# A change to a kernel

A Trainium2 kernel in raw Bass for eight cores. Each change is traced through the code before it is run; then its result is given, and at the end why.

## The inputs

From the reference program:

~~~python
kernel_name = 'mk_seq_preln_d1_jaxref_2048_846929'
def setup_inputs(seed: int = 0):
    np.random.seed(seed)
    _w = jnp.asarray
    def _L0_attn_setup():
        import jax, jax.numpy as jnp
        import numpy as np
        B, T, D, S = (4, 4096, 2048, 2048)
        EPS = 1e-05
        def _rmsnorm(x, w, eps):
            var = jnp.mean(jnp.square(x), axis=-1, keepdims=True)
            return x * jax.lax.rsqrt(var + eps) * w
        def _linear_scan(f, z):
            def step(h, fz):
                f_t, z_t = fz
                h = f_t * h + z_t
                return (h, h)
            h0 = jnp.zeros((f.shape[0], f.shape[2]), dtype=f.dtype)
            fT = jnp.swapaxes(f, 0, 1)
            zT = jnp.swapaxes(z, 0, 1)
            _, hs = jax.lax.scan(step, h0, (fT, zT))
            return jnp.swapaxes(hs, 0, 1)
        key = jax.random.key(seed)
        ks = jax.random.split(key, 10)
        sd = 1.0 / np.sqrt(D)
        ss = 1.0 / np.sqrt(S)
        return {'x': jax.random.normal(ks[0], (B, T, D), dtype=jnp.float32), 'rms_w': jnp.ones((D,), dtype=jnp.float32), 'Wf_w': jax.random.uniform(ks[1], (S, D), minval=-sd, maxval=sd, dtype=jnp.float32), 'Wf_b': jax.random.uniform(ks[2], (S,), minval=-sd, maxval=sd, dtype=jnp.float32), 'Wzg_w': jax.random.uniform(ks[3], (S, D), minval=-sd, maxval=sd, dtype=jnp.float32), 'Wz_w': jax.random.uniform(ks[4], (S, D), minval=-sd, maxval=sd, dtype=jnp.float32), 'Wga_w': jax.random.uniform(ks[5], (S, D), minval=-sd, maxval=sd, dtype=jnp.float32), 'Wgb_w': jax.random.uniform(ks[6], (S, D), minval=-sd, maxval=sd, dtype=jnp.float32), 'Wout_w': jax.random.uniform(ks[7], (D, S), minval=-ss, maxval=ss, dtype=jnp.float32), 'Wout_b': jax.random.uniform(ks[8], (D,), minval=-ss, maxval=ss, dtype=jnp.float32)}
    _L0_attn_in = _L0_attn_setup()
    def _L0_ffn_setup():
        import jax, jax.numpy as jnp
        import numpy as np
        TOPK = 2
        key = jax.random.key(seed)
        ks = jax.random.split(key, 6)
        B, T, H, S, r, ad = (2, 4096, 2048, 32, 16, 32)
        h = jax.random.normal(ks[0], (B, T, H), dtype=jnp.float32)
        Wr = jax.random.normal(ks[1], (S, H), dtype=jnp.float32) * 0.02
        U = jax.random.normal(ks[2], (S, H, r), dtype=jnp.float32) * 0.02
        V = jax.random.normal(ks[3], (S, r, H), dtype=jnp.float32) * 0.02
        attr = jax.random.normal(ks[4], (S, ad), dtype=jnp.float32) * 0.02
        Wa = jax.random.normal(ks[5], (1, ad), dtype=jnp.float32) * 0.02
        return {'h': h, 'Wr': Wr, 'U': U, 'V': V, 'attr': attr, 'Wa': Wa}
    _L0_ffn_in = _L0_ffn_setup()
    _d = {
        "L0_attn_x": _L0_attn_in["x"],
        "L0_attn_rms_w": _L0_attn_in["rms_w"],
        "L0_attn_Wf_w": _L0_attn_in["Wf_w"],
        "L0_attn_Wf_b": _L0_attn_in["Wf_b"],
        "L0_attn_Wzg_w": _L0_attn_in["Wzg_w"],
        "L0_attn_Wz_w": _L0_attn_in["Wz_w"],
        "L0_attn_Wga_w": _L0_attn_in["Wga_w"],
        "L0_attn_Wgb_w": _L0_attn_in["Wgb_w"],
        "L0_attn_Wout_w": _L0_attn_in["Wout_w"],
        "L0_attn_Wout_b": _L0_attn_in["Wout_b"],
        "L0_ffn_Wr": _L0_ffn_in["Wr"],
        "L0_ffn_U": _L0_ffn_in["U"],
        "L0_ffn_V": _L0_ffn_in["V"],
        "L0_ffn_attr": _L0_ffn_in["attr"],
        "L0_ffn_Wa": _L0_ffn_in["Wa"],
    }
    _x0 = _d["L0_attn_x"]
    _d["L0_attn_x"] = jax.random.normal(jax.random.fold_in(jax.random.key(seed), 1), (8, 2048, 2048), dtype=_x0.dtype)
    del _x0
    return _d
~~~

## The kernel

This version passes the check below. Parts that the changes do not touch are left out, as marked.

~~~python
import numpy as np
from contextlib import ExitStack
import concourse.bass as bass
import concourse.mybir as mybir
from concourse.bass_utils import run_bass_kernel_spmd
F32 = mybir.dt.float32
BF16 = mybir.dt.bfloat16
AF = mybir.ActivationFunctionType
ALU = mybir.AluOpType
AX = mybir.AxisListType
EPS = 1e-5
D = T = S = 2048
NE, R, AD = 32, 16, 32
KD = 16
NC = 16
NJ = 8
H = 512
GA, GB, ZG, Z, F = range(5)
A11, S3, A12, A22, S1, S2, S4 = range(7)
B11, T4, B21, B22, T1, T2, T3 = range(7)
BANK_A, BANK_D, BANK_B, BANK_C = range(4)
PRODUCTS = (("P1", A11, B11, BANK_A), ("P6", S2, T2, BANK_D), ("P7", S3, T3, BANK_B),
            ("P5", S1, T1, BANK_C), ("P2", A12, B21, BANK_A), ("P4", A22, T4, BANK_B),
            ("P3", S4, B22, BANK_C))
BANK_OF = {"11": BANK_A, "22": BANK_D, "21": BANK_B, "12": BANK_C}
STEPS = [(p, b, sc) for p, b in ((GA, 0), (GB, 0), (GA, 1), (GB, 1), (ZG, 0), (ZG, 1), (Z, 0), (Z, 1), (F, 0), (F, 1))
         for sc in range(2)]
NS = len(STEPS)
GROUPS = [(0, p, 1) for p in range(5)]
GROUPS += [(j, p, i) for j in range(1, NJ)
           for p, i in ((GA, 0), (GA, 1), (GB, 0), (GB, 1), (ZG, 0), (ZG, 1), (Z, 0), (F, 0), (Z, 1), (F, 1))]
NG = len(GROUPS)
WHEN = {key: g for g, key in enumerate(GROUPS)}
SET_OF = [5 + g if j == 0 else 5 * j + 5 + p for g, (j, p, i) in enumerate(GROUPS)]
NSET = SET_OF[-1] + 1
FIRST = {m: SET_OF.index(m) for m in range(5, NSET)}
LAST = {m: NG - 1 - SET_OF[::-1].index(m) for m in range(5, NSET)}
SUMS_IN = {FIRST[m] - (1 if m <= 10 or m % 5 == F else 2): m for m in range(6, NSET)}
def v_bank(c, n):
    return n if c >= NC - 3 else (4, 5, 6, 4)[n]
def step_bank(h):
    return 2 * ((h // 2) % 2) + h % 2
def base_of(g):
    return 4 * ((g + 1) % 2)
def quarter(step):
    return str(step[1] + 1) + str(step[2] + 1)
BY_DMA = 8
TR_BEHIND = {1: (4,), 3: (5, 6, 7), 5: (8,), 6: (9,), 7: (10,), 8: (11,), 10: (12,), 11: (13,), 13: (14,), 14: (15,)}
STATS_IN = {4: 9, 5: 10, 6: 11, 7: 12, 8: 13, 9: 14, 10: 15}
def tr_bank(c):
    return (4, 6, 0, 2)[c] if c < 4 else 4 + 2 * (c % 2)
QUARTERS = (B11, B21, T4, B22)
WEIGHTS_BEHIND = (3, 4, 7)
class Signal:
    def __init__(self, sem, known, step=1):
        self.sem, self.known, self.step = sem, known, step
        self.n = 0
        self.table = {}
    def mark(self, *key):
        self.n += self.step
        self.table[key] = self.n
        return self.step
    def at(self, *key):
        return self.known[key] if self.known else self.step
def build_program():
    return emit_program(emit_program({})[1])[0]
def emit_program(tables):
    nc = bass.Bass("TRN2", target_bir_lowering=False)
    x_h = nc.dram_tensor("x", [T, D], F32, kind="ExternalInput")
    wp_h = nc.dram_tensor("wp", [5 * NJ * 128, 4096], F32, kind="ExternalInput")
    wo_h = nc.dram_tensor("wo", [4 * 128, KD * 512], F32, kind="ExternalInput")
    u_h = nc.dram_tensor("u", [128, KD * 512], F32, kind="ExternalInput")
    v_h = nc.dram_tensor("v", [128, 4 * D], F32, kind="ExternalInput")
    wr_h = nc.dram_tensor("wr", [128, KD * NE], F32, kind="ExternalInput")
    rmsfb_h = nc.dram_tensor("rmsfb", [128, 2 * KD], F32, kind="ExternalInput")
    woutb_h = nc.dram_tensor("woutb", [1, D], F32, kind="ExternalInput")
    attwa_h = nc.dram_tensor("attwa", [AD, NE + 128], F32, kind="ExternalInput")
    id_h = nc.dram_tensor("idm", [128, 128], F32, kind="ExternalInput")
    out_h = nc.dram_tensor("out", [T, D], F32, kind="ExternalOutput")
    wob_h = nc.dram_tensor("wob", [4 * 128, KD * 512], BF16, kind="Internal")
    ub_h = nc.dram_tensor("ub", [128, KD * 512], BF16, kind="Internal")
    vb_h = nc.dram_tensor("vb", [128, 4 * D], BF16, kind="Internal")
    gs_h = nc.dram_tensor("gs", [8 * 128, 14 * 256], BF16, kind="Internal")
    es = ExitStack()
    E = es.enter_context
    aop = E(nc.sbuf_tensor("aop", [128, 2 * 7 * 8 * H], BF16))
    wset = E(nc.sbuf_tensor("wset", [128, 3 * 7 * 1024], BF16))
    cu = E(nc.sbuf_tensor("cu", [128, 6 * H], F32))
    sg = E(nc.sbuf_tensor("sg", [128, 2 * 2 * 1024], BF16))
    og = E(nc.sbuf_tensor("og", [128, 2 * 2 * 1024], BF16))
    zb = E(nc.sbuf_tensor("zb", [128, 2 * 2 * 1024], BF16))
    fh = E(nc.sbuf_tensor("fh", [128, 4 * 1024], BF16))
    idbf = E(nc.sbuf_tensor("idbf", [128, 128], BF16))
    rmsfb = E(nc.sbuf_tensor("rmsfb_s", [128, 2 * KD], F32))
    wr_sb = E(nc.sbuf_tensor("wr_sb", [128, KD * NE], BF16))
    attwa = E(nc.sbuf_tensor("attwa_s", [AD, NE + 128], F32))
    bout3 = E(nc.sbuf_tensor("bout3", [128, 512], F32))
    awb = E(nc.sbuf_tensor("awb", [128, NE], F32))
    s0 = E(nc.sbuf_tensor("s0", [128, 2], BF16))
    stats = E(nc.sbuf_tensor("stats", [128, 2 * 24], F32))
    lnp = E(nc.sbuf_tensor("lnp", [128, NC * 12], F32))
    l2 = E(nc.sbuf_tensor("l2", [128, 2 * 8], F32))
    rt = E(nc.sbuf_tensor("rt", [128, 2 * 16], F32))
    top8 = E(nc.sbuf_tensor("top8", [128, 2 * 8], F32))
    zap = E(nc.sbuf_tensor("zap", [128, 2 * NE], F32))
    msk = E(nc.sbuf_tensor("msk", [128, 2 * NE], F32))
    pexp = E(nc.sbuf_tensor("pexp", [128, 2 * NE], F32))
    g0 = E(nc.sbuf_tensor("g0", [128, 2 * NE], F32))
    junk = E(nc.sbuf_tensor("junk", [128, 2 * NE], F32))
    ps = [E(nc.psum_tensor(f"ps{i}", [128, 512], F32)) for i in range(8)]
    rmsw, wfb = rmsfb[:, 0:KD], rmsfb[:, KD:2 * KD]
    def a_op(i, op):
        return aop[:, (i * 7 + op) * 8 * H:(i * 7 + op + 1) * 8 * H]
    def w_op(m, op):
        return wset[:, ((m % 3) * 7 + op) * 1024:((m % 3) * 7 + op + 1) * 1024]
    def c_u(g, k):
        return cu[:, ((g % 2) * 3 + k) * H:((g % 2) * 3 + k + 1) * H]
    def block_of(buf, i, q):
        off = (i * 2 + int(q[1]) - 1) * 1024 + (int(q[0]) - 1) * H
        return buf[:, off:off + H]
    def state_of(buf, i, b):
        return buf[:, (i * 2 + b) * 1024:(i * 2 + b + 1) * 1024]
    def fb_of(q):
        off = (int(q[1]) - 1) * 1024 + (int(q[0]) - 1) * H
        return fh[:, off:off + H]
    xin0 = [a_op(i, op).bitcast(F32) for i in range(2) for op in (S1, S2, S4)]
    xn0 = [sg[:, 2048:4096], og[:, 2048:4096], zb[:, 2048:4096]]
    wstage = [a_op(1, op).bitcast(F32) for op in (A11, A12, S3, A22)] + [cu[:, 0:2048], fh[:].bitcast(F32)]
    aop0 = aop[:, 0:7 * 8 * H]
    aop1 = aop[:, 7 * 8 * H:14 * 8 * H]
# ... lines 131 to 146 left out
    def signal(name, step=1):
        signals[name] = Signal(E(nc.semaphore(name)), tables.get(name, {}), step)
        return signals[name]
    xt_ld = [signal(f"xt_ld{b}", 16) for b in range(3)]
    rms_ld = signal("rms_ld", 16)
# ... lines 152 to 154 left out
    x_ld = [signal(f"x_ld{b}", 16) for b in range(6)]
    st_ld = [signal(f"st_ld{b}", 16) for b in range(6)]
    w_ld = [signal(f"w_ld{s}", 16) for s in range(3)]
    cast_st = signal("cast_st", 16)
# ... lines 159 to 167 left out
    pe_aw = signal("pe_aw")
    pe_tr = signal("pe_tr")
    pe_prod = signal("pe_prod")
    pe_wout = signal("pe_wout")
# ... lines 172 to 178 left out
    act_ev = signal("act_ev")
# ... lines 180 to 183 left out
    act_route = signal("act_route")
    dve_init = signal("dve_init")
    dve_ln = signal("dve_ln")
    dve_ev = signal("dve_ev")
    dve_ssum = signal("dve_ssum")
    dve_tsum = signal("dve_tsum")
    dve_u = signal("dve_u")
    dve_gate = signal("dve_gate")
    dve_x1 = signal("dve_x1")
    dve_ln2 = signal("dve_ln2")
    dve_route = signal("dve_route")
    dve_out = signal("dve_out")
    def pool_program(e):
        def load_w(m):
            if m in (3, 4, 5, 6, 7):
                e.wait_ge(pe_prod.sem, pe_prod.at("step", m - 3, 1, 1))
            elif m >= 8:
                e.wait_ge(pe_prod.sem, pe_prod.at(LAST[m - 3], "P3"))
            n = m if m < 5 else m - 5
            e.dma_start(out=wset[:, (m % 3) * 7168:(m % 3) * 7168 + 4096],
                        in_=wp_h[n * 128:(n + 1) * 128, :]).then_inc(w_ld[m % 3].sem, w_ld[m % 3].mark(m))
        def xn_of(c):
            w = lnp[:, c * 12:(c + 1) * 12]
            e.wait_ge(x_ld[c % 6].sem, x_ld[c % 6].at(c))
            e.wait_ge(act_ln.sem, act_ln.at("shift", c))
            if c >= BY_DMA + 3:
                e.wait_ge(xt_ld[c % 3].sem, xt_ld[c % 3].at(c - 3, 1))
            elif c >= 3:
                e.wait_ge(pe_tr.sem, pe_tr.at(c - 3))
            e.tensor_scalar(xn0[c % 3], xin0[c % 6], w[:, 7:8], w[:, 10:11], ALU.mult, ALU.add
                            ).then_inc(pool_xn.sem, pool_xn.mark(c))
        def cast_w(m, q):
            half = QUARTERS[q] // 2
            e.wait_ge(st_ld[2 * m + half].sem, st_ld[2 * m + half].at(m, half))
            e.tensor_copy(w_op(m, QUARTERS[q]), wstage[2 * m + half][:, (QUARTERS[q] % 2) * 1024:(QUARTERS[q] % 2 + 1) * 1024]
                          ).then_inc(pool_w.sem, pool_w.mark(m, q))
        e.dma_start(out=idbf[:], in_=id_h[:, :]).then_inc(idbf_ld.sem, idbf_ld.mark("all"))
        for c in range(NC):
            xn_of(c)
            if c in WEIGHTS_BEHIND:
                for q in range(4):
                    cast_w(WEIGHTS_BEHIND.index(c), q)
            if c in (11, 13):
                load_w(c // 2 - 2)
        for m in range(5, NSET):
            load_w(m)
            if m == 8:
                e.dma_start(out=wr_sb[:], in_=wr_h[:, :]).then_inc(wr_ld.sem, wr_ld.mark("all"))
            if 12 <= m < 28 and m % 4 == 0:
                q = (m - 12) // 4
                e.dma_start(out=wob_h[q * 128:(q + 1) * 128, :], in_=wo_h[q * 128:(q + 1) * 128, :]
                            ).then_inc(cast_st.sem, cast_st.mark("wo", q))
            if m == 28:
                e.dma_start(out=ub_h[:, :], in_=u_h[:, :]).then_inc(cast_st.sem, cast_st.mark("u"))
            if m == 32:
                e.dma_start(out=vb_h[:, :], in_=v_h[:, :]).then_inc(cast_st.sem, cast_st.mark("all"))
    def sync_program(e):
        def load_x(c):
            if c >= 6:
                e.wait_ge(pool_xn.sem, pool_xn.at(c - 6))
            e.dma_start(out=xin0[c % 6], in_=x_h[c * 128:(c + 1) * 128, :]
                        ).then_inc(x_ld[c % 6].sem, x_ld[c % 6].mark(c))
        def transpose_by_dma(c):
            e.wait_ge(pool_xn.sem, pool_xn.at(c))
            i, half, t0 = c // 8, (c // 4) % 2, (c % 4) * 128
            for kh in range(2):
                dst = a_op(i, (A11, A12, S3, A22)[2 * half + kh]).rearrange("p (k t) -> p k t", k=8)
                e.dma_start_transpose(out=dst[:, :, t0:t0 + 128], in_=xn0[c % 3][:, kh * 1024:(kh + 1) * 1024]
                                      ).then_inc(xt_ld[c % 3].sem, xt_ld[c % 3].mark(c, kh))
        for c in range(NC):
            load_x(c)
            if c >= 14:
                transpose_by_dma(c - 6)
            if c in WEIGHTS_BEHIND:
                m = WEIGHTS_BEHIND.index(c)
                for half in range(2):
                    e.dma_start(out=wstage[2 * m + half], in_=wp_h[m * 128:(m + 1) * 128, half * 2048:(half + 1) * 2048]
                                ).then_inc(st_ld[2 * m + half].sem, st_ld[2 * m + half].mark(m, half))
        for c in range(10, NC):
            transpose_by_dma(c)
        gs_v = gs_h.ap().rearrange("(q p) (k t) -> p q k t", p=128, t=256)
        for j in range(NJ - 1):
            for i in range(2):
                for b in range(2):
                    e.wait_ge(dve_gate.sem, dve_gate.at(j, i, "gated", b))
                    e.dma_start(out=gs_v[:, 4 * i:4 * i + 4, 2 * j + b, :],
                                in_=state_of(og, i, b).rearrange("p (q t) -> p q t", q=4)
                                ).then_inc(g_st[2 * i + b].sem, g_st[2 * i + b].mark(j))
        for b in range(2):
            e.wait_ge(g_st[b].sem, g_st[b].at(NJ - 2))
        e.wait_ge(pe_prod.sem, pe_prod.at(LAST[NSET - 3], "P3"))
        load_g(e, 0)
        e.dma_start(out=wset[:, 3584:6656].bitcast(F32), in_=woutb_h[:, 0:1536].to_broadcast([128, 1536])
                    ).then_inc(b_ld.sem, b_ld.mark("012"))
        e.dma_start(out=bout[3], in_=woutb_h[:, 1536:2048].to_broadcast([128, 512])
                    ).then_inc(b_ld.sem, b_ld.mark("all"))
        e.wait_ge(pe_prod.sem, pe_prod.at(LAST[NSET - 2], "P3"))
        load_x2(e, 0)
        e.wait_ge(pe_prod.sem, pe_prod.at(NG - 1, "P3"))
        e.dma_start(out=wo_sb[3], in_=wob_h[384:512, :]).then_inc(wo_ld[3].sem, wo_ld[3].mark("all"))
        e.dma_start(out=u_sb, in_=ub_h[:, :]).then_inc(uv_ld[0].sem, uv_ld[0].mark("all"))
        e.wait_ge(dve_gate.sem, dve_gate.at(NJ - 1, 1, "gated", 1))
        load_x2(e, 1)
        load_g(e, 1)
        def h2t_dma(c):
            e.wait_ge(act_ln2.sem, act_ln2.at("h2", c))
            e.wait_ge(dve_ln2.sem, dve_ln2.at("h2", c))
            if c >= 2:
                e.wait_ge(pe_route.sem, pe_route.at(c - 2, "hu"))
            e.dma_start_transpose(out=h2t[c % 2].rearrange("p (k t) -> p k t", k=KD), in_=h2[c % 2]
                                  ).then_inc(h2t_ld[c % 2].sem, h2t_ld[c % 2].mark(c))
        def gut_dma(c):
            e.wait_ge(dve_route.sem, dve_route.at(c, "gu"))
            if c >= 2:
                e.wait_ge(pe_v.sem, pe_v.at(c - 2, 3))
            e.dma_start_transpose(out=gut[c % 2].rearrange("p (k t) -> p k t", k=4), in_=gu[c % 2]
                                  ).then_inc(gut_ld[c % 2].sem, gut_ld[c % 2].mark(c))
# ... lines 301 to 313 left out
                    for b in range(2, 4):
                        e.wait_ge(g_st[b].sem, g_st[b].at(NJ - 2))
                load_g(e, c // 2 + 2)
            if c >= 2:
                store_out(e, c - 2)
        store_out(e, NC - 2)
        for n in range(4):
            e.wait_ge(dve_out.sem, dve_out.at(NC - 1, n))
            e.dma_start(out=out_h[(NC - 1) * 128:NC * 128, n * 512:(n + 1) * 512],
                        in_=x1[(NC - 1) % 4][:, n * 512:(n + 1) * 512]
                        ).then_inc(out_st[(NC - 1) % 4].sem, out_st[(NC - 1) % 4].mark(NC - 1))
        for c in range(NC - 4, NC):
            e.wait_ge(out_st[c % 4].sem, out_st[c % 4].at(c))
    def load_x2(e, c):
        e.dma_start(out=xin2[c % 2], in_=x_h[c * 128:(c + 1) * 128, :]
                    ).then_inc(x2_ld[c % 2].sem, x2_ld[c % 2].mark(c))
    def load_g(e, q):
        e.dma_start(out=gin[q % 2], in_=gs_h[q * 128:(q + 1) * 128, :]
                    ).then_inc(g_ld[q % 2].sem, g_ld[q % 2].mark(q))
    def store_out(e, c):
        e.wait_ge(dve_out.sem, dve_out.at(c, 3))
        e.dma_start(out=out_h[c * 128:(c + 1) * 128, :], in_=x1[c % 4]
                    ).then_inc(out_st[c % 4].sem, out_st[c % 4].mark(c))
    def wait_evac(e, c):
        e.wait_ge(dve_ev.sem, dve_ev.at(c))
        if c < BY_DMA:
            e.wait_ge(act_ev.sem, act_ev.at(c, KD - 1))
    def tensor_program(e):
        def transpose_x(c):
            e.wait_ge(pool_xn.sem, pool_xn.at(c))
            if c >= 4:
                wait_evac(e, c - 2 if c >= 6 else c - 4)
            for k in range(KD):
                ins = e.transpose(psb[tr_bank(c) + k // 8][:, (k % 8) * 128:(k % 8 + 1) * 128],
                                  xn0[c % 3][:, k * 128:(k + 1) * 128], idbf[:])
            ins.then_inc(pe_tr.sem, pe_tr.mark(c))
        def step(h):
            p, b, sc = STEPS[h]
            if b == 0 and p < 3:
                e.wait_ge(pool_w.sem, pool_w.at(p, 2 * sc + 1))
            elif b == 0 and sc == 0:
                e.wait_ge(w_ld[p % 3].sem, w_ld[p % 3].at(p))
            if h >= 4:
                free(0, STEPS[h - 4][0], 0, quarter(STEPS[h - 4]))
            out = ps[step_bank(h)][:]
            for k in range(KD):
                if h in (0, 4) and k % 8 == 0:
                    for c in range(h, h + 4):
                        if k == 0:
                            e.wait_ge(dve_ev.sem, dve_ev.at(c))
                        else:
                            e.wait_ge(act_ev.sem, act_ev.at(c, KD - 1))
                ins = e.matmul(out, w_op(p, ((B11, T4), (B21, B22))[k // 8][sc])[:, (k % 8) * 128:(k % 8 + 1) * 128],
                               a_op(0, ((A11, A12), (S3, A22))[b][k // 8])[:, (k % 8) * H:(k % 8 + 1) * H],
                               start=(k == 0), stop=(k == KD - 1))
            ins.then_inc(pe_prod.sem, pe_prod.mark("step", p, b, sc))
        def product(g, name, op, wop, bank):
            j, p, i = GROUPS[g]
            m = SET_OF[g]
            out = ps[base_of(g) + bank][:]
            for kk in range(8):
                ins = e.matmul(out, w_op(m, wop)[:, kk * 128:(kk + 1) * 128],
                               a_op(i, op)[:, kk * H:(kk + 1) * H],
                               start=(kk == 0 and name in ("P1", "P6", "P7", "P5")), stop=(kk == 7),
                               skip_group_check=True)
            ins.then_inc(pe_prod.sem, pe_prod.mark(g, name))
        def free(j, p, i, q):
            if p in (GA, ZG, F):
                e.wait_ge(act_gate.sem, act_gate.at(j, p, i, q))
            else:
                e.wait_ge(dve_gate.sem, dve_gate.at(j, p, i, q))
        def bank_free(g, q):
            if g == 1:
                h = NS - 4 + BANK_OF[q]
                free(0, STEPS[h][0], 0, quarter(STEPS[h]))
            elif g >= 2:
                free(*GROUPS[g - 2], q)
        e.wait_ge(idbf_ld.sem, idbf_ld.at("all"))
        for c in range(4):
            transpose_x(c)
        for h in range(NS):
            step(h)
            if h == 17:
                e.wait_ge(att_ld.sem, att_ld.at("all"))
                wait_evac(e, NC - 1)
                e.matmul(ps[7][:, 0:NE], attwa[:, NE:NE + 128], attwa[:, 0:NE], start=True, stop=True
                         ).then_inc(pe_aw.sem, pe_aw.mark("all"))
            for c in TR_BEHIND.get(h, ()):
                if c < BY_DMA:
                    transpose_x(c)
        for g in range(NG):
            j, p, i = GROUPS[g]
            m = SET_OF[g]
            for name, op, wop, bank in PRODUCTS:
                if name == "P1":
                    e.wait_ge(w_ld[m % 3].sem, w_ld[m % 3].at(m))
                    if g == 0:
                        wait_evac(e, NC - 2)
                        wait_evac(e, NC - 1)
                    bank_free(g, "11")
                elif name == "P6":
                    e.wait_ge(dve_tsum.sem, dve_tsum.at(m, "T2"))
                    if g in (0, 5):
                        e.wait_ge(dve_ssum.sem, dve_ssum.at(i, "S2"))
                    bank_free(g, "22")
                elif name == "P7":
                    e.wait_ge(dve_tsum.sem, dve_tsum.at(m, "T3"))
                    if g in (0, 5):
                        e.wait_ge(dve_ssum.sem, dve_ssum.at(i, "S3"))
                    bank_free(g, "21")
                elif name == "P5":
                    if g == 0:
                        e.wait_ge(act_aw.sem, act_aw.at("all"))
                    bank_free(g, "12")
                elif name == "P2":
                    e.wait_ge(act_c1.sem, act_c1.at(g))
                elif name == "P4":
                    e.wait_ge(dve_tsum.sem, dve_tsum.at(m, "T4"))
                    e.wait_ge(dve_u.sem, dve_u.at(g, "u3"))
                elif name == "P3":
                    if g in (0, 5):
                        e.wait_ge(dve_ssum.sem, dve_ssum.at(i, "S4"))
# ... lines 436 to 438 left out
        def transpose_gu(c):
            e.wait_ge(dve_route.sem, dve_route.at(c, "gu"))
            for k in range(4):
                ins = e.transpose(gut_ps[:, k * 128:(k + 1) * 128], gu[c % 2][:, k * 128:(k + 1) * 128], idbf[:])
            ins.then_inc(pe_route.sem, pe_route.mark(c, "gut"))
        def v_of(c, ns):
            if c < NC - 3:
                e.wait_ge(gut_ld[c % 2].sem, gut_ld[c % 2].at(c))
            else:
                e.wait_ge(act_route.sem, act_route.at(c, "gut"))
            for n in ns:
                if c == NC - 3:
                    e.wait_ge(dve_x1.sem, dve_x1.at(NC - 1, n))
                elif c > NC - 3:
                    e.wait_ge(dve_out.sem, dve_out.at(c - 1, n))
                elif n == 3:
                    e.wait_ge(dve_out.sem, dve_out.at(c, 0))
                for k in range(4):
# ... lines 457 to 460 left out
        def transpose_h2(c):
            e.wait_ge(act_ln2.sem, act_ln2.at("h2", c))
            e.wait_ge(dve_ln2.sem, dve_ln2.at("h2", c))
            e.wait_ge(dve_out.sem, dve_out.at(NC - 4, 3))
            for k in range(KD):
                ins = e.transpose(psb[4 + k // 8][:, (k % 8) * 128:(k % 8 + 1) * 128],
                                  h2[c % 2][:, k * 128:(k + 1) * 128], idbf[:])
            ins.then_inc(pe_h2t.sem, pe_h2t.mark(c))
        def scores_and_u(c):
            if c < NC - 2:
                e.wait_ge(h2t_ld[c % 2].sem, h2t_ld[c % 2].at(c))
            else:
                if c == NC - 2:
                    e.wait_ge(act_route.sem, act_route.at(NC - 3, "gut"))
# ... lines 475 to 518 left out
    def wout(e, c, n):
# ... lines 520 to 525 left out
        for k in range(KD):
            if k == KD - 2 and n == 0 and c in (0, 8):
                e.wait_ge(dve_gate.sem, dve_gate.at(NJ - 1, c // 8, "gated", 1))
            if k < KD - 2:
                tokens = gt[:, k * 256 + (c % 2) * 128:k * 256 + (c % 2 + 1) * 128]
            else:
                tokens = state_of(og, c // 8, k - KD + 2)[:, (c % 8) * 128:(c % 8 + 1) * 128]
            ins = e.matmul(ps[n][:], tokens,
# ... lines 534 to 536 left out
    def scalar_program(e):
        def scale_of(c):
            w = lnp[:, c * 12:(c + 1) * 12]
            e.wait_ge(dve_ln.sem, dve_ln.at("stat", c))
            e.activation(w[:, 4:6], w[:, 2:4], AF.Ln).then_inc(act_ln.sem, act_ln.mark("ln", c))
            e.wait_ge(act_ln.sem, act_ln.at("ln", c))
            e.activation(w[:, 6:8], w[:, 4:6], AF.Exp, scale=-0.5).then_inc(act_ln.sem, act_ln.mark("rs", c))
            e.wait_ge(act_ln.sem, act_ln.at("rs", c))
            e.activation(w[:, 9:11], w[:, 6:8], AF.Identity, scale=w[:, 11:12]
                         ).then_inc(act_ln.sem, act_ln.mark("shift", c))
        def evac_of(c):
            i, half, t0 = c // 8, (c // 4) % 2, (c % 4) * 128
            e.wait_ge(pe_tr.sem, pe_tr.at(c))
            for k in range(8, KD):
                dst = a_op(i, (A11, A12, S3, A22)[2 * half + k // 8])
                e.activation(dst[:, (k % 8) * H + t0:(k % 8) * H + t0 + 128],
                             psb[tr_bank(c) + k // 8][:, (k % 8) * 128:(k % 8 + 1) * 128], AF.Identity,
                             scale=rmsw[:, k:k + 1]).then_inc(act_ev.sem, act_ev.mark(c, k))
        def bias_of(c, n):
            if c > 0:
                e.wait_ge(dve_x1.sem, dve_x1.at(c - 1, n))
            e.activation(ps[n][:], bout[n], AF.Identity,
                         bias=lnp[:, c * 12 + 9:c * 12 + 10]).then_inc(act_bias.sem, act_bias.mark(c, n))
        def gate_of(j, p, i, q, bank):
            if p == F:
                blk = 2 * j + int(q[1]) - 1
                if (j, i) != (0, 0):
                    jp, ip = (j, 0) if i else (j - 1, 1)
                    e.wait_ge(dve_gate.sem, dve_gate.at(jp, ip, "scan", int(q[1]) - 1))
                e.activation(fb_of(q), bank[:], AF.Sigmoid, bias=wfb[:, blk:blk + 1]
                             ).then_inc(act_gate.sem, act_gate.mark(j, p, i, q))
                return
            if p == ZG:
                e.wait_ge(dve_gate.sem, dve_gate.at(j, GB, i, q))
            elif j > 0:
                e.wait_ge(dve_gate.sem, dve_gate.at(j - 1, Z, i, q))
            elif i == 1:
                for c in range(NC - 3, NC):
                    e.wait_ge(xt_ld[c % 3].sem, xt_ld[c % 3].at(c, 1))
            e.activation(block_of(sg, i, q), bank[:], AF.Silu if p == GA else AF.Sigmoid
                         ).then_inc(act_gate.sem, act_gate.mark(j, p, i, q))
        def group_gate(g, q):
            if q == "11":
                e.wait_ge(pe_prod.sem, pe_prod.at(g, "P2"))
            else:
                e.wait_ge(dve_u.sem, dve_u.at(g, q))
            gate_of(*GROUPS[g], q, ps[base_of(g) + BANK_OF[q]])
        e.dma_start(out=rmsfb[:], in_=rmsfb_h[:, :]).then_inc(rms_ld.sem, rms_ld.mark("all"))
        e.dma_start(out=attwa[:], in_=attwa_h[:, :]).then_inc(att_ld.sem, att_ld.mark("all"))
        e.wait_ge(dve_init.sem, dve_init.at("junk"))
        e.activation(junk[:, 1:2], junk[:, 0:1], AF.Exp)
        scale_of(0)
        scale_of(1)
        e.wait_ge(rms_ld.sem, rms_ld.at("all"))
        evac_of(0)
        scale_of(2)
        scale_of(3)
        evac_of(1)
        evac_of(2)
        evac_of(3)
        scale_of(4)
        def step_gates(h):
            for k in (h - 1, h):
                p, b, sc = STEPS[k]
                e.wait_ge(pe_prod.sem, pe_prod.at("step", p, b, sc))
                gate_of(0, p, 0, quarter(STEPS[k]), ps[step_bank(k)])
        step_gates(1)
        scale_of(5)
        evac_of(4)
        scale_of(6)
        scale_of(7)
        evac_of(5)
        evac_of(6)
        evac_of(7)
        scale_of(8)
        for h in range(4, NS):
            if h in STATS_IN:
                scale_of(STATS_IN[h])
            if STEPS[h][2] == 1 and STEPS[h][0] in (GA, ZG, F):
                step_gates(h)
        e.wait_ge(pe_aw.sem, pe_aw.at("all"))
        e.activation(awb[:], ps[7][:, 0:NE], AF.Sigmoid).then_inc(act_aw.sem, act_aw.mark("all"))
        for g in range(NG):
            gates = GROUPS[g][1] in (GA, ZG, F)
            e.wait_ge(pe_prod.sem, pe_prod.at(g, "P1"))
            if g >= 2:
                e.wait_ge(dve_u.sem, dve_u.at(g - 2, "u2"))
            e.activation(c_u(g, 0), ps[base_of(g) + BANK_A][:], AF.Identity).then_inc(act_c1.sem, act_c1.mark(g))
            if g == NG - 2:
                for n in range(3):
                    if n == 0:
                        e.wait_ge(cast_st.sem, cast_st.at("all"))
                        e.wait_ge(pe_prod.sem, pe_prod.at(NG - 3, "P3"))
                    e.dma_start(out=wo_sb[n], in_=wob_h[n * 128:(n + 1) * 128, :]
                                ).then_inc(wo_ld[n].sem, wo_ld[n].mark("all"))
            if gates:
                group_gate(g, "22")
                group_gate(g, "11")
                if g == NG - 1:
                    e.wait_ge(b_ld.sem, b_ld.at("all"))
                    for q in ("22", "11", "21", "12"):
                        e.wait_ge(dve_gate.sem, dve_gate.at(NJ - 1, Z, 1, q))
                    for n in range(4):
                        bias_of(0, n)
# ... lines 641 to 656 left out
        def gut_of(c):
            e.wait_ge(pe_route.sem, pe_route.at(c, "gut"))
            if c >= 2:
                e.wait_ge(pe_v.sem, pe_v.at(c - 2, 3))
            e.activation(gut[c % 2], gut_ps, AF.Identity).then_inc(act_route.sem, act_route.mark(c, "gut"))
        def h2t_of(c):
            e.wait_ge(pe_h2t.sem, pe_h2t.at(c))
            if c >= 2:
                e.wait_ge(pe_route.sem, pe_route.at(c - 2, "hu"))
            e.activation(h2t[c % 2][:, 1024:2048], psb[5], AF.Identity
                         ).then_inc(act_ln2.sem, act_ln2.mark("h2t", c))
        def exp_of(c):
            r = rt[:, (c % 2) * 16:(c % 2 + 1) * 16]
            e.wait_ge(dve_route.sem, dve_route.at(c, "msk"))
            e.activation(pexp[:, (c % 2) * NE:(c % 2 + 1) * NE], sc_ps, AF.Exp,
                         bias=r[:, 0:1], accum_out=r[:, 1:2]).then_inc(act_route.sem, act_route.mark(c, "exp"))
# ... lines 673 to 690 left out
    def vector_program(e):
        def stats_of(c):
# ... lines 693 to 705 left out
            e.tensor_scalar_mul(w[:, 11:12], w[:, 0:1], -1.0).then_inc(dve_ln.sem, dve_ln.mark("stat", c))
        def evac_of(c):
            i, half, t0 = c // 8, (c // 4) % 2, (c % 4) * 128
            dst = a_op(i, S3 if half else A11).rearrange("p (k t) -> p k t", k=8)[:, :, t0:t0 + 128]
            e.wait_ge(pe_tr.sem, pe_tr.at(c))
            e.tensor_tensor(dst, psb[tr_bank(c)].rearrange("p (k t) -> p k t", k=8),
                            rmsw[:, 0:8].rearrange("p (k o) -> p k o", o=1).to_broadcast([128, 8, 128]),
                            ALU.mult).then_inc(dve_ev.sem, dve_ev.mark(c))
        def rms_of(c):
            half, t0 = (c // 4) % 2, (c % 4) * 128
            e.wait_ge(xt_ld[c % 3].sem, xt_ld[c % 3].at(c, 1))
            for kh in range(2):
                blk = a_op(1, (A11, A12, S3, A22)[2 * half + kh]).rearrange("p (k t) -> p k t", k=8)[:, :, t0:t0 + 128]
                ins = e.tensor_tensor(blk, blk, rmsw[:, 8 * kh:8 * kh + 8].rearrange("p (k o) -> p k o", o=1
                                      ).to_broadcast([128, 8, 128]), ALU.mult)
            ins.then_inc(dve_ev.sem, dve_ev.mark(c))
        def s_sums_12(i):
            wait_evac(e, 8 * i + 6)
            wait_evac(e, 8 * i + 7)
            e.wait_ge(pool_xn.sem, pool_xn.at(NC - 1))
            e.tensor_tensor(a_op(i, S1), a_op(i, S3), a_op(i, A22), ALU.add
                            ).then_inc(dve_ssum.sem, dve_ssum.mark(i, "S1"))
            e.wait_ge(dve_ssum.sem, dve_ssum.n)
            e.tensor_tensor(a_op(i, S2), a_op(i, S1), a_op(i, A11), ALU.subtract
                            ).then_inc(dve_ssum.sem, dve_ssum.mark(i, "S2"))
            e.wait_ge(dve_ssum.sem, dve_ssum.n)
        def s_sums_34(i):
            if i == 0:
                e.wait_ge(pe_prod.sem, pe_prod.at("step", F, 1, 1))
            e.tensor_tensor(a_op(i, S3), a_op(i, A11), a_op(i, S3), ALU.subtract
                            ).then_inc(dve_ssum.sem, dve_ssum.mark(i, "S3"))
            e.tensor_tensor(a_op(i, S4), a_op(i, A12), a_op(i, S2), ALU.subtract
                            ).then_inc(dve_ssum.sem, dve_ssum.mark(i, "S4"))
        def t_sums(m):
            e.wait_ge(w_ld[m % 3].sem, w_ld[m % 3].at(m))
            e.tensor_tensor(w_op(m, T1), w_op(m, T4), w_op(m, B11), ALU.subtract).then_inc(dve_tsum.sem, dve_tsum.mark(m, "T1"))
            e.tensor_tensor(w_op(m, T3), w_op(m, B22), w_op(m, T4), ALU.subtract).then_inc(dve_tsum.sem, dve_tsum.mark(m, "T3"))
            e.wait_ge(dve_tsum.sem, dve_tsum.n)
            e.tensor_tensor(w_op(m, T2), w_op(m, B22), w_op(m, T1), ALU.subtract).then_inc(dve_tsum.sem, dve_tsum.mark(m, "T2"))
            e.wait_ge(dve_tsum.sem, dve_tsum.n)
            e.tensor_tensor(w_op(m, T4), w_op(m, B21), w_op(m, T2), ALU.subtract).then_inc(dve_tsum.sem, dve_tsum.mark(m, "T4"))
        def gate_of(j, p, i, q, bank):
            if j == 0 and i == 1:
                for c in range(NC - 3, NC):
                    e.wait_ge(xt_ld[c % 3].sem, xt_ld[c % 3].at(c, 1))
            if p == GB:
                e.wait_ge(act_gate.sem, act_gate.at(j, GA, i, q))
                if j > 0:
                    e.wait_ge(g_st[2 * i + int(q[1]) - 1].sem, g_st[2 * i + int(q[1]) - 1].at(j - 1))
                dst = block_of(og, i, q)
            else:
                e.wait_ge(act_gate.sem, act_gate.at(j, ZG, i, q))
                dst = block_of(zb, i, q)
            e.tensor_tensor(dst, bank[:], block_of(sg, i, q), ALU.mult
                            ).then_inc(dve_gate.sem, dve_gate.mark(j, p, i, q))
        def group_gate(g, q):
            if q == "11":
                e.wait_ge(pe_prod.sem, pe_prod.at(g, "P2"))
            else:
                e.wait_ge(dve_u.sem, dve_u.at(g, q))
            gate_of(*GROUPS[g], q, ps[base_of(g) + BANK_OF[q]])
        def scan(j, i, b):
            e.wait_ge(act_gate.sem, act_gate.at(j, F, i, "2" + str(b + 1)))
            e.wait_ge(act_gate.sem, act_gate.at(j, F, i, "1" + str(b + 1)))
            e.wait_ge(dve_gate.sem, dve_gate.n)
            e.tensor_tensor_scan(fh[:, (2 + b) * 1024:(3 + b) * 1024], fh[:, b * 1024:(b + 1) * 1024],
                                 state_of(zb, i, b), s0[:, b:b + 1] if i else 0.0, ALU.mult, ALU.add
                                 ).then_inc(dve_gate.sem, dve_gate.mark(j, i, "scan", b))
        def gated(j, i, b):
            e.wait_ge(dve_gate.sem, dve_gate.at(j, i, "scan", b))
            hb = fh[:, (2 + b) * 1024:(3 + b) * 1024]
            if i == 0:
                e.tensor_copy(s0[:, b:b + 1], hb[:, 1023:1024]).then_inc(dve_gate.sem, dve_gate.mark(j, i, "state", b))
            e.tensor_tensor(state_of(og, i, b), state_of(og, i, b), hb, ALU.mult
                            ).then_inc(dve_gate.sem, dve_gate.mark(j, i, "gated", b))
        e.memset(junk[:], 0.0).then_inc(dve_init.sem, dve_init.mark("junk"))
        for c in range(4):
            stats_of(c)
        e.wait_ge(rms_ld.sem, rms_ld.at("all"))
        for c in range(4):
            evac_of(c)
        stats_of(4)
        stats_of(5)
        stats_of(6)
        evac_of(4)
        stats_of(7)
        evac_of(5)
        evac_of(6)
        evac_of(7)
        def step_gate(h):
            p, b, sc = STEPS[h]
            e.wait_ge(pe_prod.sem, pe_prod.at("step", p, b, sc))
            gate_of(0, p, 0, quarter(STEPS[h]), ps[step_bank(h)])
        step_gate(2)
        step_gate(3)
        stats_of(8)
        for h in range(4, NS):
            if h in STATS_IN:
                stats_of(STATS_IN[h])
            if STEPS[h][0] in (GB, Z):
                step_gate(h)
            for c in TR_BEHIND.get(h, ()):
                rms_of(c)
            if h == 14:
                s_sums_12(1)
                s_sums_34(1)
            if h == 15:
                t_sums(5)
                s_sums_12(0)
        scan(0, 0, 0)
        for g in range(NG):
            j, p, i = GROUPS[g]
            base = base_of(g)
            bank_b, bank_c, bank_d = ps[base + BANK_B], ps[base + BANK_C], ps[base + BANK_D]
            c1, u2, u3 = c_u(g, 0), c_u(g, 1), c_u(g, 2)
            jp, pp, ip = GROUPS[g - 1] if g > 0 else (0, F, 0)
            after = pp == F
            e.wait_ge(pe_prod.sem, pe_prod.at(g, "P6"))
            e.wait_ge(act_c1.sem, act_c1.at(g))
            e.tensor_tensor(u2, bank_d[:], c1, ALU.add).then_inc(dve_u.sem, dve_u.mark(g, "u2"))
            e.wait_ge(pe_prod.sem, pe_prod.at(g, "P7"))
            e.wait_ge(dve_u.sem, dve_u.at(g, "u2"))
            e.tensor_tensor(u3, bank_b[:], u2, ALU.add).then_inc(dve_u.sem, dve_u.mark(g, "u3"))
            e.wait_ge(pe_prod.sem, pe_prod.at(g, "P5"))
            e.wait_ge(dve_u.sem, dve_u.at(g, "u3"))
            e.tensor_tensor(bank_d[:], bank_c[:], u3, ALU.add).then_inc(dve_u.sem, dve_u.mark(g, "22"))
            if after:
                scan(jp, ip, 1)
# ... lines 834 to 914 left out
    def h2t_half(e, c):
        e.wait_ge(pe_h2t.sem, pe_h2t.at(c))
        if c >= 2:
            e.wait_ge(pe_route.sem, pe_route.at(c - 2, "hu"))
        e.tensor_copy(h2t[c % 2][:, 0:1024], psb[4]).then_inc(dve_ln2.sem, dve_ln2.mark("h2t", c))
# ... lines 920 to 933 left out
    def route_tail(e, c):
# ... lines 935 to 956 left out
        if 2 <= c < NC - 1:
            e.wait_ge(gut_ld[c % 2].sem, gut_ld[c % 2].at(c - 2))
        elif c == NC - 1:
            e.wait_ge(pe_route.sem, pe_route.at(c - 2, "gut"))
        e.scalar_tensor_tensor(gu[b].rearrange("p (e r) -> p e r", r=R),
# ... lines 962 to 964 left out
    def add_v(e, c):
        for n in range(4):
            cols = slice(n * 512, (n + 1) * 512)
            e.wait_ge(pe_v.sem, pe_v.at(c, n))
            e.tensor_tensor(x1[c % 4][:, cols], x1[c % 4][:, cols], ps[v_bank(c, n)][:], ALU.add
                            ).then_inc(dve_out.sem, dve_out.mark(c, n))
    with es, nc.Block() as block:
# ... lines 972 to 975 left out
        block.vector(vector_program)
    return nc, {name: s.table for name, s in signals.items()}
def host_layouts(ins):
    order = ("Wga_w", "Wgb_w", "Wzg_w", "Wz_w", "Wf_w")
    f32 = lambda name: np.asarray(ins[name], dtype=np.float32)
    wp = np.empty((NJ, 5, 128, 2, 2, 8, 128), dtype=np.float32)
    for pr, name in enumerate(order):
        W = f32(f"L0_attn_{name}").reshape(NJ, 2, 128, 2, 8, 128)
# ... lines 984 to 996 left out
    idm = np.eye(128, dtype=np.float32)
    return dict(wp=wp, wo=wo, u=u, v=v, wr=wr, rmsfb=rmsfb, woutb=woutb,
                attwa=attwa, idm=idm)
def kernel(**ins):
    x = np.asarray(ins["L0_attn_x"], dtype=np.float32)
    B = x.shape[0]
# ... lines 1003 to 1010 left out
    out = np.stack([np.asarray(res.results[b]["out"]) for b in range(B)], axis=0)
    return out.astype(np.float32)
~~~

## The check

Each version is built for the chip and then run in the instruction-level simulator with its race detector on. The run must end, and the outputs must be finite and agree with the reference within bounds. A version can fail by a data race, a semaphore race, a deadlock, NaN or inf, wrong values, a read of memory that it has not written, or a refusal by the build. The simulator fills memory that was never written with NaN and refuses most reads of bytes that still belong to an earlier tile. The race detector takes semaphore waits and drains, with what follows from them, as order. Queue order serves between TensorE's matmuls and transposes, except in the row-tile case below; on another engine it does not order a compute instruction's write after an earlier compute instruction's read, whatever the distance. It also counts as data races, when nothing orders them, two engines on one PSUM bank and 32-partition quadrant, reads included; two matmuls from different row tiles of one tiling mode into one bank and quadrant; and two Pool instructions in which different Q7 cores both read or both write the same 16 partitions, the cores being counted from each operand's start partition. A wait on an engine's compute instruction covers its earlier compute instructions. Most reads of SBUF or PSUM bytes last written under another tensor's name are refused, padding included.

## Change 1, to the kernel above

~~~diff
--- before.py
+++ after.py
@@ -44,11 +44,11 @@
     return 4 * ((g + 1) % 2)
 def quarter(step):
     return str(step[1] + 1) + str(step[2] + 1)
-BY_DMA = 8
+BY_DMA = (9, 11, 13, 15)
 TR_BEHIND = {1: (4,), 3: (5, 6, 7), 5: (8,), 6: (9,), 7: (10,), 8: (11,), 10: (12,), 11: (13,), 13: (14,), 14: (15,)}
 STATS_IN = {4: 9, 5: 10, 6: 11, 7: 12, 8: 13, 9: 14, 10: 15}
 def tr_bank(c):
-    return (4, 6, 0, 2)[c] if c < 4 else 4 + 2 * (c % 2)
+    return (4, 6, 0, 2)[c] if c < 4 else 4 + 2 * (c % 2) if c < 8 else 4 + c % 4
 QUARTERS = (B11, B21, T4, B22)
 WEIGHTS_BEHIND = (3, 4, 7)
 class Signal:
@@ -206,7 +206,7 @@
             w = lnp[:, c * 12:(c + 1) * 12]
             e.wait_ge(x_ld[c % 6].sem, x_ld[c % 6].at(c))
             e.wait_ge(act_ln.sem, act_ln.at("shift", c))
-            if c >= BY_DMA + 3:
+            if c - 3 in BY_DMA:
                 e.wait_ge(xt_ld[c % 3].sem, xt_ld[c % 3].at(c - 3, 1))
             elif c >= 3:
                 e.wait_ge(pe_tr.sem, pe_tr.at(c - 3))
@@ -243,24 +243,20 @@
                 e.wait_ge(pool_xn.sem, pool_xn.at(c - 6))
             e.dma_start(out=xin0[c % 6], in_=x_h[c * 128:(c + 1) * 128, :]
                         ).then_inc(x_ld[c % 6].sem, x_ld[c % 6].mark(c))
-        def transpose_by_dma(c):
+        for c in range(NC):
+            load_x(c)
+            if c in WEIGHTS_BEHIND:
+                m = WEIGHTS_BEHIND.index(c)
+                for half in range(2):
+                    e.dma_start(out=wstage[2 * m + half], in_=wp_h[m * 128:(m + 1) * 128, half * 2048:(half + 1) * 2048]
+                                ).then_inc(st_ld[2 * m + half].sem, st_ld[2 * m + half].mark(m, half))
+        for c in BY_DMA:
             e.wait_ge(pool_xn.sem, pool_xn.at(c))
             i, half, t0 = c // 8, (c // 4) % 2, (c % 4) * 128
             for kh in range(2):
                 dst = a_op(i, (A11, A12, S3, A22)[2 * half + kh]).rearrange("p (k t) -> p k t", k=8)
                 e.dma_start_transpose(out=dst[:, :, t0:t0 + 128], in_=xn0[c % 3][:, kh * 1024:(kh + 1) * 1024]
                                       ).then_inc(xt_ld[c % 3].sem, xt_ld[c % 3].mark(c, kh))
-        for c in range(NC):
-            load_x(c)
-            if c >= 14:
-                transpose_by_dma(c - 6)
-            if c in WEIGHTS_BEHIND:
-                m = WEIGHTS_BEHIND.index(c)
-                for half in range(2):
-                    e.dma_start(out=wstage[2 * m + half], in_=wp_h[m * 128:(m + 1) * 128, half * 2048:(half + 1) * 2048]
-                                ).then_inc(st_ld[2 * m + half].sem, st_ld[2 * m + half].mark(m, half))
-        for c in range(10, NC):
-            transpose_by_dma(c)
         gs_v = gs_h.ap().rearrange("(q p) (k t) -> p q k t", p=128, t=256)
         for j in range(NJ - 1):
             for i in range(2):
@@ -336,12 +332,14 @@
                     ).then_inc(out_st[c % 4].sem, out_st[c % 4].mark(c))
     def wait_evac(e, c):
         e.wait_ge(dve_ev.sem, dve_ev.at(c))
-        if c < BY_DMA:
+        if c not in BY_DMA:
             e.wait_ge(act_ev.sem, act_ev.at(c, KD - 1))
     def tensor_program(e):
         def transpose_x(c):
             e.wait_ge(pool_xn.sem, pool_xn.at(c))
-            if c >= 4:
+            if c >= 10:
+                wait_evac(e, c - 4 if c > 10 else 7)
+            elif c >= 4:
                 wait_evac(e, c - 2 if c >= 6 else c - 4)
             for k in range(KD):
                 ins = e.transpose(psb[tr_bank(c) + k // 8][:, (k % 8) * 128:(k % 8 + 1) * 128],
@@ -395,12 +393,13 @@
             step(h)
             if h == 17:
                 e.wait_ge(att_ld.sem, att_ld.at("all"))
-                wait_evac(e, NC - 1)
+                wait_evac(e, NC - 2)
                 e.matmul(ps[7][:, 0:NE], attwa[:, NE:NE + 128], attwa[:, 0:NE], start=True, stop=True
                          ).then_inc(pe_aw.sem, pe_aw.mark("all"))
             for c in TR_BEHIND.get(h, ()):
-                if c < BY_DMA:
-                    transpose_x(c)
+                if c in BY_DMA:
+                    continue
+                transpose_x(c)
         for g in range(NG):
             j, p, i = GROUPS[g]
             m = SET_OF[g]
@@ -571,7 +570,8 @@
             elif j > 0:
                 e.wait_ge(dve_gate.sem, dve_gate.at(j - 1, Z, i, q))
             elif i == 1:
-                for c in range(NC - 3, NC):
+                e.wait_ge(pe_tr.sem, pe_tr.at(NC - 2))
+                for c in (NC - 3, NC - 1):
                     e.wait_ge(xt_ld[c % 3].sem, xt_ld[c % 3].at(c, 1))
             e.activation(block_of(sg, i, q), bank[:], AF.Silu if p == GA else AF.Sigmoid
                          ).then_inc(act_gate.sem, act_gate.mark(j, p, i, q))
@@ -612,6 +612,9 @@
         for h in range(4, NS):
             if h in STATS_IN:
                 scale_of(STATS_IN[h])
+            for c in TR_BEHIND.get(h, ()):
+                if c not in BY_DMA:
+                    evac_of(c)
             if STEPS[h][2] == 1 and STEPS[h][0] in (GA, ZG, F):
                 step_gates(h)
         e.wait_ge(pe_aw.sem, pe_aw.at("all"))
@@ -746,7 +749,8 @@
             e.tensor_tensor(w_op(m, T4), w_op(m, B21), w_op(m, T2), ALU.subtract).then_inc(dve_tsum.sem, dve_tsum.mark(m, "T4"))
         def gate_of(j, p, i, q, bank):
             if j == 0 and i == 1:
-                for c in range(NC - 3, NC):
+                e.wait_ge(pe_tr.sem, pe_tr.at(NC - 2))
+                for c in (NC - 3, NC - 1):
                     e.wait_ge(xt_ld[c % 3].sem, xt_ld[c % 3].at(c, 1))
             if p == GB:
                 e.wait_ge(act_gate.sem, act_gate.at(j, GA, i, q))
@@ -805,7 +809,10 @@
             if STEPS[h][0] in (GB, Z):
                 step_gate(h)
             for c in TR_BEHIND.get(h, ()):
-                rms_of(c)
+                if c in BY_DMA:
+                    rms_of(c)
+                else:
+                    evac_of(c)
             if h == 14:
                 s_sums_12(1)
                 s_sums_34(1)
~~~

### Trace

1. The hunks in the diff's order.
 - `BY_DMA` becomes the tuple (9, 11, 13, 15); `tr_bank` gains a branch for c >= 8 (PSUM banks 4 to 7).
 - `xn_of`: the reuse wait for `xn0[c % 3]` picks `xt_ld` or `pe_tr` by membership of c - 3.
 - `sync_program`: all loads come first, then the DMA transposes of the four odd chunks.
 - `wait_evac`: the `act_ev` wait applies to chunks not in `BY_DMA`.
 - `transpose_x`: new bank waits from c = 10 on.
 - h == 17: `wait_evac(e, NC - 2)` before the `ps[7]` matmul; PE now transposes 8, 10, 12, 14.
 - Both `gate_of`: `pe_tr.at(14)` plus `xt_ld` of 13 and 15.
 - Scalar loop: `evac_of` for even chunks. Vector loop: `evac_of` or `rms_of`.

2. Banks. `tr_bank` gives 8→4, 10→6, 12→4, 14→6, each using that bank and the next. The earlier users are 0→4, 1→6, 4→4, 5→6, 6→4, 7→6. Waits in `transpose_x`: c = 8 takes `wait_evac(e, 6)`, the last user of 4/5. c = 10 takes 7, the last user of 6/7. c = 12 takes 8 and c = 14 takes 10. Each wait holds `dve_ev` (Vector reads the lower bank) and `act_ev` at k = 15 (Scalar reads the upper bank). The PSUM page makes two engines on one bank and quadrant an error; here the readers sit in different banks and PE returns only after both. Steps use banks 0 to 3 through `step_bank`, so they are disjoint from these.

3. Does the attention matmul on `ps[7]` still follow the last reader? Chunk 14 is the last writer of banks 6 and 7; `wait_evac(e, 14)` takes both engines. Later P5 of group 0 goes to 4 + 3 = 7 behind `act_aw`. P1 of group 0 writes bank 4, last used by chunk 12, and waits for 14 on both semaphores, which covers 12. That holds.

4. Slots of `xn0`. Chunks by slot: 0 has 9, 12, 15; 1 has 10, 13; 2 has 8, 11, 14. Pool's waits: c = 10 `pe_tr.at(7)`, 11 `pe_tr.at(8)`, 12 `xt_ld[0].at(9, 1)`, 13 `pe_tr.at(10)`, 14 `xt_ld[2].at(11, 1)`, 15 `pe_tr.at(12)`. All these keys are marked by the new emission, since PE marks 0 to 8, 10, 12, 14 and sync marks the four odd chunks. Every overwrite has its reader's completion.

5. Counts of `xt_ld`, where the DMA page warns that two DMAs on one semaphore can fill each other's count. `xt_ld[0]`: chunk 9 gives 16 and 32, chunk 15 gives 48 and 64; [1]: chunk 13 ends at 32; [2]: chunk 11 ends at 32. Every wait is for kh = 1, so for both DMAs in full. Can chunk 15's increments satisfy the wait for 32 early? Chunk 15 is issued after `pool_xn.at(15)`, and Pool has itself waited 32 at c = 12. No.

6. Data in `a_op(1, ...)`. Chunk 8 lands in A11/A12 at t0 = 0, 9 at 128, 10 at 256, 11 at 384; 12 to 15 do the same in S3/A22. Even chunks: Vector writes k 0..7 into A11 or S3, Scalar writes k 8..15 into A12 or A22, both times `rmsw`. Odd chunks: DMA writes both halves, then `rms_of` scales both. Every chunk is scaled exactly once, in distinct bytes.
 These buffers first held `wstage` 0 to 3. Pool reads those in `cast_w` after `xn_of(3)` and `xn_of(4)`, before `pool_xn` of 8; `pe_tr.at(8)` stands behind `pool_xn.at(8)`, and the DMA of 9 behind `pool_xn.at(9)`. Both are ordered after the casts.

7. Do the sums and products see all of it? `s_sums_12(1)` waits 14 and 15: `act_ev.at(14, 15)` covers Scalar's chunks 8, 10, 12 and 14; `dve_ev.at(15)` covers every Vector scaling, each of which waited for its DMA or for PE's transpose. P1 of group 0 takes the same pair. `s_sums_12(0)` asks for 6 and 7, both with marks on both engines. Nothing escapes.

8. Deadlock, first on sync. Now load 15 precedes transpose 9. Load 15 needs `pool_xn.at(9)`, which needs `pe_tr.at(6)` and the shift of 9, made at h = 4; no DMA transpose is in that chain. Transpose 11 needs `pool_xn.at(11)`, hence `pe_tr.at(8)`; 13 needs `pe_tr.at(10)`; 15 needs `pe_tr.at(12)`. Pool's xn 12 waits for transpose 9 and xn 14 for transpose 11, each already ahead on sync. `load_w(3)` waits for step 5 and `load_w(4)` for step 7, before chunks 12 and 14 are wanted.

9. Deadlock on PE, Scalar and Vector.
 - First trip, h = 5: PE runs step 5, then transpose 8. Scalar runs `scale_of(10)` (Vector makes its statistics before `evac_of(8)`), then `evac_of(8)`, then gates 4 and 5. Step 8 is the first that needs gate 4, and transpose 8 needs none of them.
 - h = 6: Vector's `step_gate(6)` needs Scalar's gate 4, then `rms_of(9)`, which step 8 above makes reachable.
 - Middle, h = 10: both make chunk 15's statistics and scale before waiting on `pe_tr.at(12)`. PE's step 10 needs only Vector's gate 6; transpose 12 needs evacuation 8 and xn 12.
 - Last, h = 13 and 14: transpose 14 follows step 13, whose bank frees from Scalar's gate 9. Step 14 frees from Scalar's gate 10, made at h = 11, ahead of Scalar's `evac_of(14)`. Vector's `rms_of(15)` needs xn 15 and transpose 15; its sums then need Scalar's evacuation 14, which waits on PE alone.
 No cycle appears.

10. Writes to the second halves of `sg`, `og`, `zb` in the i = 1 gates. Last readers: `sg` chunk 15 (DMA), `og` 13 (DMA), `zb` 14 (PE). `pe_tr.at(14)` and the two `xt_ld` waits name all three; earlier PE reads are covered by the later transpose, and chunks 9 and 11 by Pool's reuse waits. For j = 0, Scalar waits at GA and its ZG comes later in its own stream. That closes too.

11. Legality and transposes. The new PE transposes have the operand shapes of chunks 4 to 7. All DMA transposes remain on sync, one stream, so the crossbar corruption between streams that the Trainium skill describes under DMA Transpose does not arise. `stats_of` is left out, and nothing printed changes it.

12. Weighing: no fault was found. The riskiest new access is PE's transposes of 10 and 14 into banks 6 and 7 and the matmul after them; `wait_evac(e, c - 4 if c > 10 else 7)` and `wait_evac(e, NC - 2)` close it. The forecast is that the version passes.

Verdict before the run: it passes the check (chance of passing: 92 in 100).

### Result

The version passed the check.

## Why change 1 passed

A near version failed with a data race:

~~~text
PsumBankConflict: PSUM bank conflict (core 0): PE WRITE(ps7) and the earlier Activation READ(ps7) both use PSUM bank 7, partitions 0-31, and nothing orders them: the earlier instruction is Activation instruction #155 and engine PE is only synchronized with Activation instructions through #147.
Prior Instruction I-453 : ACT Activation out=[dt.bfloat16@aop_set+44800:[[57344, 128], [1, 128]]] in=[dt.bfloat16@ps7_set+896:[[1024, 128], [1, 128]], 0, dt.float32@rmsfb_s_set+15:[[32, 128], [1, 1]], 0] func=ActivationFunctionType.Identity  update:S[act_ev]++1
[cut]
~~~

From that version to this one:

~~~diff
--- before.py
+++ after.py
@@ -339,5 +339,5 @@
             e.wait_ge(pool_xn.sem, pool_xn.at(c))
             if c >= 10:
-                wait_evac(e, c - 4)
+                wait_evac(e, c - 4 if c > 10 else 7)
             elif c >= 4:
                 wait_evac(e, c - 2 if c >= 6 else c - 4)
@@ -394,5 +394,5 @@
             if h == 17:
                 e.wait_ge(att_ld.sem, att_ld.at("all"))
-                wait_evac(e, NC - 1)
+                wait_evac(e, NC - 2)
                 e.matmul(ps[7][:, 0:NE], attwa[:, NE:NE + 128], attwa[:, 0:NE], start=True, stop=True
                          ).then_inc(pe_aw.sem, pe_aw.mark("all"))
~~~

The place most easily broken is the reuse of PSUM bank 7 by the `attwa` matmul at `h == 17`. Its last reader is Scalar's `evac_of(14)`: `tr_bank(14)` is 6, so k = 8 to 15 sit in bank 7. `wait_evac(e, NC - 2)` closes it, because 14 is not in `BY_DMA` and so `act_ev.at(14, 15)` is awaited.

The near version had `wait_evac(e, NC - 1)`. Chunk 15 is in `BY_DMA`, so only `dve_ev` was awaited. The message names that reader: `aop_set+44800` is 28672 + 12288 + 3840, the second half's `A22` at k offset 7 and t0 = 256, which is chunk 14; `rmsfb_s_set+15` and `ps7_set+896` give k = 15. The part of the message shown prints no operands for PE; the `ps[7]` matmul is the only PE write to bank 7 after transpose 14 and before group 0's own `wait_evac`, since the steps write banks 0 to 3.

The other hunk does not bear on this. For c = 10 the old wait was on chunk 6, but `step(4)` had already waited `act_ev.at(7, KD - 1)` and `dve_ev.at(7)`, and transpose 10 follows step 7.

The rule, from the check and the PSUM page: two engines may not touch one bank and quadrant at once, so PE must wait on Scalar.

On a chip. No chip run of this version is shown, and a pass in the simulator leaves that open.

The trace in hindsight. The forecast was right. Step 3 decided it: it asks whether "the attention matmul on `ps[7]`" follows the last reader and finds chunk 14 with both semaphores; the near version's message names Scalar's read of that chunk, which counts on `act_ev`.

Step 2's wait on 7 for c = 10 is correct, but step 12 credits it as a closing line, although `step(4)` had already awaited `act_ev` and `dve_ev` for chunks 4 to 7; a wait on 6 would have been enough there.

The pass settles, in the simulator, the deadlock walk of steps 8 and 9 and the slot waits of steps 4 and 10. `stats_of` is left out, and step 11 rested on nothing printed changing it.

To carry over. When work on a buffer is split between two engines, check that each later reuse of a PSUM bank stands behind a wait on the chunk that last used that bank or on a later one, and that the helper's wait for the chunk it names covers both readers.
